# Two graph aggregation layers, each with residual and layer norm

A Trainium2 kernel in raw Bass, and a series of changes to it. Each change is traced through the code, then its result is given.

The kernel walks 32 blocks of 512 adjacency rows: blocks 0 to 15 are layer 0 and blocks 16 to 31 are layer 1. Sync loads adjacency chunks into the four slots of `ring`. For each of 33 groups per block, the tensor engine transposes its part of the chunk into `turn_ps`, the scalar and vector engines split it into `a_hi` and `a_lo`, and the tensor engine accumulates the products in `acc`. While block `blk` runs, block `blk - 1` is finished: `evict` copies `acc` to `acc_sb`, `fold` writes `epi`, and the vector engine and gpsimd do the residual and layer norm; in layer 0, `turn_x1`, `project` and `scale_h` also prepare `rhs1`. Counting semaphores such as `turned`, `lo_made`, `multiplied` and `acc_out` order the engines, with wait values computed from the block and group numbers.

## The reference

~~~python
import numpy as np
import jax
import jax.numpy as jnp
def _softmax(x, axis=-1):
    return jax.nn.softmax(x, axis=axis)
def _gelu(x):
    return jax.nn.gelu(x, approximate=True)
def _silu(x):
    return jax.nn.silu(x)
def _sigmoid(x):
    return jax.nn.sigmoid(x)
def _layernorm(x, axis=-1, eps=1e-05):
    m = jnp.mean(x, axis=axis, keepdims=True)
    v = jnp.var(x, axis=axis, keepdims=True)
    return (x - m) / jnp.sqrt(v + eps)
def _scatter_add(tgt, idx, src, axis=0):
    return tgt.at[idx].add(src)
def _segment_sum(src, seg, n):
    return jax.ops.segment_sum(src, seg, n)
kernel_name = 'mk_adj_resnorm_d2_adj_r2_586d00'
def setup_inputs(seed: int=0):
    np.random.seed(seed)
    _w = jnp.asarray
    def _rec_inputs():
        import jax
        import jax.numpy as jnp
        _gk = jax.random.key(seed)
        x = -0.000929 + 1 * jax.random.normal(jax.random.fold_in(_gk, 1), (8192, 64), jnp.float32)
        _w = (1.0 + jnp.arange(8192, dtype=jnp.float32)) ** (-0.5)
        _w = _w / _w.mean()
        _pij = jnp.clip(0.000244141 * _w[:, None] * _w[None, :], 0.0, 1.0)
        _a = jax.random.uniform(jax.random.fold_in(_gk, 2), (8192, 8192)) < _pij
        _a = jnp.logical_or(_a, jnp.eye(8192, dtype=bool))
        _af = _a.astype(jnp.float32)
        _af = _af * jax.random.uniform(jax.random.fold_in(_gk, 3), (8192, 8192), jnp.float32, 0.05, 1)
        adj = _af
        return (x, adj)
    x, adj = _rec_inputs()
    def _L0_gnn_setup():
        import jax, jax.numpy as jnp
        import numpy as np
        P_DROP = 0.1
        key = jax.random.key(seed)
        k1, k2, k3 = jax.random.split(key, 3)
        N, D = (8192, 64)
        x = jax.random.normal(k1, (N, D), dtype=jnp.float32)
        adj = jax.random.uniform(k2, (N, N), dtype=jnp.float32)
        u = jax.random.uniform(k3, (N, D), dtype=jnp.float32)
        return {'x': x, 'adj': adj, 'u': u}
    _L0_gnn_all = _L0_gnn_setup()
    _L0_gnn_in = {k: v for k, v in _L0_gnn_all.items() if k in ('u',)}
    del _L0_gnn_all
    def _L1_gnn_setup():
        import jax, jax.numpy as jnp
        import numpy as np
        N = 5000
        DIN = 64
        DOUT = 64
        key = jax.random.key(seed)
        kx, ka, kw = jax.random.split(key, 3)
        x = jax.random.normal(kx, (N, DIN), dtype=jnp.float32)
        u = jax.random.uniform(ka, (N, N), dtype=jnp.float32)
        adj = (u < 0.01).astype(jnp.float32)
        adj = jnp.maximum(adj, adj.T) * (1.0 - jnp.eye(N, dtype=jnp.float32))
        W = jax.random.normal(kw, (DIN, DOUT), dtype=jnp.float32) * (1.0 / np.sqrt(DIN))
        b = jnp.zeros((DOUT,), dtype=jnp.float32)
        return {'x': x, 'adj_matrix': adj, 'W': W, 'b': b}
    _L1_gnn_all = _L1_gnn_setup()
    _L1_gnn_in = {k: v for k, v in _L1_gnn_all.items() if k in ('W', 'b')}
    del _L1_gnn_all
    return {'x': x, 'adj': adj, 'L0_gnn_u': _L0_gnn_in['u'], 'L1_gnn_W': _L1_gnn_in['W'], 'L1_gnn_b': _L1_gnn_in['b']}
def reference(x, adj, L0_gnn_u, L1_gnn_W, L1_gnn_b):
    import jax
    import jax.numpy as jnp
    def _L0_gnn_ref(x, adj, u):
        import jax, jax.numpy as jnp
        import numpy as np
        P_DROP = 0.1
        keep = (u >= P_DROP).astype(x.dtype)
        x_drop = x * keep / (1.0 - P_DROP)
        return jnp.matmul(adj, x_drop)
    def _L1_gnn_ref(x, adj_matrix, W, b):
        import jax, jax.numpy as jnp
        import numpy as np
        N = 5000
        DIN = 64
        DOUT = 64
        n = adj_matrix.shape[0]
        a = adj_matrix + jnp.eye(n, dtype=adj_matrix.dtype)
        degree = jnp.sum(a, axis=1)
        d_is = jnp.power(degree, -0.5)
        d_is = jnp.where(jnp.isinf(d_is), 0.0, d_is)
        a_norm = d_is[:, None] * a * d_is[None, :]
        h = x @ W + b
        out = jnp.maximum(a_norm @ h, 0.0)
        return out
    x = _layernorm(x + _L0_gnn_ref(x, adj, L0_gnn_u), axis=-1)
    x = _layernorm(x + _L1_gnn_ref(x, adj, L1_gnn_W, L1_gnn_b), axis=-1)
    return x
_drawn_inputs = setup_inputs
def setup_inputs(seed=0):
    import zlib
    import numpy as np
    out = dict(_drawn_inputs(seed))
    spreads = {'L1_gnn_b': (0.0, 0.1)}
    factors = {}
    for name, (base, spread) in spreads.items():
        noise = np.random.default_rng([zlib.crc32(name.encode()), seed]).standard_normal(out[name].shape)
        drawn = base * np.exp(spread * noise) if base else spread * noise
        out[name] = jnp.asarray(drawn.astype(out[name].dtype))
    for name, factor in factors.items():
        out[name] = (out[name] * factor).astype(out[name].dtype)
    return out
~~~

## The kernel

This version passes the check below.

~~~python
import concourse.bass as bass
from concourse import mybir
from contextlib import ExitStack
import numpy as np
def two_layer_graph_resnorm(nc, x, adj, u, w, b, out):
    fp32 = mybir.dt.float32
    fp32r = mybir.dt.float32r
    ALU = mybir.AluOpType
    ACT = mybir.ActivationFunctionType
    AX = mybir.AxisListType
    P = 128
    N, D = x.shape
    KEEP_FROM = 0.1
    UNDROP = float(np.float32(1.0) / np.float32(0.9))
    EPS = 1e-5
    ROWS = 512
    BLOCKS = N // ROWS
    LAST = 2 * BLOCKS - 1
    S = ROWS // P
    KT = N // P
    CHUNK = 1024
    CHUNKS = N // CHUNK
    SLOTS = 4
    PER_SLOT = CHUNKS // SLOTS
    KC = CHUNK // P
    GROUPS = [[0], [1]] + [[k, k + 1] for k in range(2, KT, 2)]
    NG = len(GROUPS)
    BUFS = 3
    assert NG % BUFS == 0
    FOLD_AT, TURN_AT, PROJECT_AT = 4, 16, 21
    EVICT_AT = 2
    PREP = 8
    PT = KT // PREP
    x_rows = x.rearrange("(t p) d -> p t d", p=P)
    u_rows = u.rearrange("(t p) d -> p t d", p=P)
    ctx = ExitStack()
    with ctx:
        def sb(name, shape, dt=fp32):
            return ctx.enter_context(nc.sbuf_tensor(name, shape, dt))
        def ps(name, shape, dt=fp32):
            return ctx.enter_context(nc.psum_tensor(name, shape, dt))
        def sem(name):
            return ctx.enter_context(nc.semaphore(name))
        ring = sb("adj_ring", [P, SLOTS, S, CHUNK])
        rhs0 = sb("rhs_layer0", [P, KT, 2 * D], fp32r)
        rhs1 = sb("rhs_layer1", [P, KT, 2 * D], fp32r)
        rhs1_f = rhs1[:].bitcast(fp32)
        xt = sb("x_table", [P, KT, D])
        drop = sb("x_dropped", [P, KT, D])
        a_hi = sb("adj_hi", [P, BUFS, 2, ROWS], fp32r)
        a_hi_f = a_hi[:].bitcast(fp32)
        a_lo = sb("adj_lo", [P, BUFS, 2, ROWS], fp32r)
        acc_sb = sb("acc_sb", [P, ROWS])
        ident = sb("ident", [P, P])
        fold0 = sb("fold0", [P, D + 1])
        fold1 = sb("fold1", [P, D])
        wb = sb("w_and_b", [D + 1, D])
        pre = sb("pre_norm", [P, S, D])
        cen = sb("centred", [P, S, D])
        sq = sb("squared", [P, S, D])
        normed = sb("normed", [P, S, D])
        hd = sb("h_scaled", [P, S, D])
        x1T = sb("x1_turned", [D + 1, ROWS])
        d_all = sb("d_table", [P, KT])
        rsum, mean, vsum, var, rstd, deg, iszero, degs, dpow, nonzero, dnow = (
            sb(n, [P, S]) for n in ("rsum", "mean", "vsum", "var", "rstd", "deg", "iszero", "degs", "dpow",
                                    "nonzero", "dnow"))
        minus_half, per_column, eps = (sb(n, [P, S]) for n in ("minus_half", "per_column", "eps"))
        turn_ps = [ps(f"turned{i}", [P, 2, ROWS]) for i in range(BUFS)]
        acc = ps("acc", [P, ROWS])
        epi = ps("epi", [P, ROWS])
        z0 = epi[:, 0:S * (D + 1)].rearrange("p (s d) -> p s d", s=S)
        z1 = epi[:, 0:S * D].rearrange("p (s d) -> p s d", s=S)
        x_in = [sem(f"x_in{i}") for i in range(PREP)]
        w_in = sem("w_in")
        adj_in = [sem(f"adj_in{i}") for i in range(SLOTS)]
        out_stored = sem("out_stored")
        consts_made = sem("consts_made")
        ones_made = sem("ones_made")
        drop_made = sem("drop_made")
        rhs0_hi = sem("rhs0_hi")
        rhs0_lo = sem("rhs0_lo")
        turned = sem("turned")
        hi_made = sem("hi_made")
        lo_made = sem("lo_made")
        multiplied = sem("multiplied")
        acc_out = sem("acc_out")
        folded = sem("folded")
        pre_made = sem("pre_made")
        sums_made = sem("sums_made")
        cen_made = sem("cen_made")
        vsums_made = sem("vsums_made")
        normed_made = sem("normed_made")
        x1_turned = sem("x1_turned")
        x1T_made = sem("x1T_made")
        projected = sem("projected")
        d_made = sem("d_made")
        hd_made = sem("hd_made")
        rhs1_hi = sem("rhs1_hi")
        rhs1_made = sem("rhs1_made")
        scaled = sem("scaled")
        relu_made = sem("relu_made")
        x1_kept = sem("x1_kept")
        pool_step = sem("pool_step")
        def blocks(eng, body):
            body(0, 0, None)
            with eng.Fori(1, BLOCKS) as i:
                body(i, 0, 0)
            body(BLOCKS, 1, 0)
            with eng.Fori(BLOCKS + 1, LAST) as i:
                body(i, 1, 1)
            body(LAST, 1, 1)
        block = ctx.enter_context(nc.Block())
        @block.sync
        def _(sp):
            def load_adj(blk, layer, c):
                row0 = (blk - layer * BLOCKS) * ROWS
                src = adj[bass.ds(row0, ROWS), c * CHUNK:(c + 1) * CHUNK].rearrange("(s p) j -> p s j", p=P)
                sp.dma_start(ring[:, c % SLOTS, :, :], src).then_inc(adj_in[c % SLOTS], 16)
            def groups_through(c):
                return next(g for g, ks in enumerate(GROUPS) if ks[-1] == (c + 1) * KC - 1) + 1
            def body(blk, layer, before):
                for c in range(CHUNKS):
                    if c >= SLOTS:
                        sp.wait_ge(turned, blk * NG + groups_through(c - SLOTS))
                    elif before is not None:
                        sp.wait_ge(turned, (blk - 1) * NG + groups_through(c - SLOTS + CHUNKS))
                    load_adj(blk, layer, c)
                    if c == CHUNKS - 1 and layer == 1 and before == 1:
                        store(blk - 1)
            def store(blk):
                sp.wait_ge(normed_made, blk + 1)
                row0 = (blk - BLOCKS) * ROWS
                sp.dma_start(out[bass.ds(row0, ROWS), :].rearrange("(s p) d -> p s d", p=P),
                             normed[:]).then_inc(out_stored, 16)
            for i in range(PREP):
                piece = slice(i * PT, (i + 1) * PT)
                sp.dma_start(xt[:, piece, :], x_rows[:, piece, :]).then_inc(x_in[i], 16)
                sp.dma_start(drop[:, piece, :], u_rows[:, piece, :]).then_inc(x_in[i], 16)
                if i == 0:
                    load_adj(0, 0, 0)
            sp.dma_start(wb[0:D, :], w).then_inc(w_in, 16)
            sp.dma_start(wb[D:D + 1, :], b.rearrange("(o d) -> o d", o=1)).then_inc(w_in, 16)
            for c in range(1, CHUNKS):
                if c >= SLOTS:
                    sp.wait_ge(turned, groups_through(c - SLOTS))
                load_adj(0, 0, c)
            with sp.Fori(1, BLOCKS) as i:
                body(i, 0, 0)
            body(BLOCKS, 1, 0)
            with sp.Fori(BLOCKS + 1, LAST) as i:
                body(i, 1, 1)
            body(LAST, 1, 1)
            store(LAST)
            sp.wait_ge(out_stored, 16 * BLOCKS)
        @block.tensor
        def _(pe):
            def turn(blk, g):
                k0, k1 = GROUPS[g][0], GROUPS[g][-1]
                if k0 % KC == 0:
                    c = k0 // KC
                    pe.wait_ge(adj_in[c % SLOTS], (blk * PER_SLOT + c // SLOTS + 1) * 16)
                for k in range(k0, k1 + 1):
                    col = (k % KC) * P
                    for s in range(S):
                        last = nc.tensor.transpose(turn_ps[g % BUFS][:, k - k0, s * P:(s + 1) * P],
                                                   ring[:, (k // KC) % SLOTS, s, col:col + P], ident[:])
                last.then_inc(turned, 1)
            def multiply(blk, layer, g):
                rhs = rhs1 if layer else rhs0
                pe.wait_ge(lo_made, blk * NG + g + 1)
                ks = GROUPS[g]
                for n, k in enumerate(ks):
                    for part in (a_hi, a_lo):
                        last = nc.tensor.matmul(acc[:], rhs[:, k, :], part[:, g % BUFS, n, :],
                                                start=(k == 0 and part is a_hi),
                                                stop=(k == KT - 1 and part is a_lo))
                last.then_inc(multiplied, 1)
            def fold(blk, layer):
                f = fold1 if layer else fold0
                width = D if layer else D + 1
                pe.wait_ge(acc_out, blk + 1)
                for s in range(S):
                    last = nc.tensor.matmul(epi[:, s * width:(s + 1) * width], acc_sb[:, s * P:(s + 1) * P], f[:],
                                            start=True, stop=True)
                last.then_inc(folded, 1)
            def turn_x1(blk):
                for s in range(S):
                    last = nc.tensor.transpose(epi[0:D, s * P:(s + 1) * P], normed[:, s, :], ident[:])
                last.then_inc(x1_turned, 1)
            def project(blk):
                pe.wait_ge(x1T_made, blk + 1)
                for s in range(S):
                    last = nc.tensor.matmul(epi[:, s * D:(s + 1) * D], x1T[:, s * P:(s + 1) * P], wb[:],
                                            start=True, stop=True)
                last.then_inc(projected, 1)
            pe.wait_ge(ones_made, 1)
            pe.wait_ge(consts_made, 4)
            pe.wait_ge(w_in, 32)
            turn(0, 0)
            turn(0, 1)
            def body(blk, layer, before):
                for g in range(NG):
                    if g + 2 < NG:
                        turn(blk, g + 2)
                    elif not (isinstance(blk, int) and blk == LAST):
                        turn(blk + 1, g + 2 - NG)
                    if before is None and GROUPS[g][0] % PT == 0:
                        pe.wait_ge(rhs0_lo, GROUPS[g][0] // PT + 1)
                    if before is not None and g == 0:
                        pe.wait_ge(acc_out, blk)
                        if layer == 1 and before == 0:
                            pe.wait_ge(rhs1_made, BLOCKS - 1)
                    if layer == 1 and before == 0 and GROUPS[g][0] == KT - S:
                        pe.wait_ge(rhs1_made, BLOCKS)
                    if before == 0 and g == TURN_AT:
                        pe.wait_ge(normed_made, blk)
                    multiply(blk, layer, g)
                    if before is None:
                        continue
                    if g == FOLD_AT:
                        if before == 0:
                            if not (isinstance(blk, int) and blk == 1):
                                pe.wait_ge(hd_made, blk - 1)
                        else:
                            pe.wait_ge(pre_made, blk - 1)
                        fold(blk - 1, before)
                    if before == 0 and g == TURN_AT:
                        turn_x1(blk - 1)
                    if before == 0 and g == PROJECT_AT:
                        project(blk - 1)
            blocks(pe, body)
            pe.wait_ge(pre_made, LAST)
            fold(LAST, 1)
        @block.scalar
        def _(act):
            def evict(blk):
                act.wait_ge(multiplied, (blk + 1) * NG)
                if not (isinstance(blk, int) and blk == 0):
                    act.wait_ge(folded, blk)
                nc.scalar.activation(acc_sb[:], acc[:], ACT.Copy).then_inc(acc_out, 1)
            def body(blk, layer, before):
                for g in range(NG):
                    n = len(GROUPS[g])
                    if before is not None and g == EVICT_AT:
                        evict(blk - 1)
                    act.wait_ge(turned, blk * NG + g + 1)
                    if g >= BUFS:
                        act.wait_ge(multiplied, blk * NG + g - BUFS + 1)
                    elif before is not None:
                        act.wait_ge(multiplied, (blk - 1) * NG + g - BUFS + NG + 1)
                    nc.scalar.activation(a_hi[:, g % BUFS, 0:n, :], turn_ps[g % BUFS][:, 0:n, :],
                                         ACT.Copy).then_inc(hi_made, 1)
                    if before == 0 and g == TURN_AT + 1:
                        act.wait_ge(x1_turned, blk)
                        nc.scalar.activation(x1T[0:D, :], epi[0:D, :], ACT.Copy).then_inc(x1T_made, 1)
                    if before == 0 and g == PROJECT_AT + 2:
                        act.wait_ge(hd_made, blk)
                        nc.scalar.activation(rhs1[:, bass.ds((blk - 1) * S, S), 0:D], hd[:],
                                             ACT.Copy).then_inc(rhs1_hi, 1)
            for i in range(PREP):
                piece = slice(i * PT, (i + 1) * PT)
                act.wait_ge(drop_made, 3 * (i + 1))
                nc.scalar.activation(rhs0[:, piece, 0:D - 1], drop[:, piece, 0:D - 1], ACT.Copy).then_inc(rhs0_hi, 1)
            blocks(act, body)
            evict(LAST)
        @block.vector
        def _(dve):
            def split_lo(blk, g):
                n = len(GROUPS[g])
                dve.wait_ge(hi_made, blk * NG + g + 1)
                nc.vector.tensor_tensor(a_lo[:, g % BUFS, 0:n, :], turn_ps[g % BUFS][:, 0:n, :],
                                        a_hi_f[:, g % BUFS, 0:n, :], ALU.subtract).then_inc(lo_made, 1)
            def residual(blk, layer):
                tiles = bass.ds((blk - layer * BLOCKS) * S, S)
                dve.wait_ge(folded, blk + 1)
                if layer == 0:
                    nc.vector.tensor_scalar(deg[:], z0[:, :, D], 1.0, None, ALU.add)
                    nc.vector.tensor_scalar(iszero[:], z0[:, :, D], 1.0, 0.0, ALU.add, ALU.is_equal)
                    nc.vector.tensor_scalar(nonzero[:], z0[:, :, D], 1.0, 0.0, ALU.add, ALU.not_equal)
                    nc.vector.tensor_tensor(pre[:], z0[:, :, 0:D], xt[:, tiles, :], ALU.add).then_inc(pre_made, 1)
                else:
                    nc.vector.tensor_tensor(pre[:], z1[:], rhs1_f[:, tiles, 0:D], ALU.add).then_inc(pre_made, 1)
            def relu_residual(blk):
                dve.wait_ge(scaled, blk - BLOCKS + 1)
                nc.vector.scalar_tensor_tensor(pre[:], pre[:], 0.0, xt[:, bass.ds((blk - BLOCKS) * S, S), :],
                                               ALU.max, ALU.add).then_inc(relu_made, 1)
                dve.wait_ge(relu_made, blk - BLOCKS + 1)
            def sums(blk, layer):
                if layer == 0:
                    dve.wait_ge(pre_made, blk + 1)
                else:
                    relu_residual(blk)
                nc.vector.tensor_reduce(rsum[:], pre[:], AX.X, ALU.add).then_inc(sums_made, 1)
            def square_sums(blk, layer):
                dve.wait_ge(cen_made, blk + 1)
                nc.vector.tensor_reduce(vsum[:], sq[:], AX.X, ALU.add).then_inc(vsums_made, 1)
            def scale_h(blk):
                dve.wait_ge(projected, blk + 1)
                dve.wait_ge(d_made, blk + 1)
                nc.vector.tensor_tensor(hd[:], z1[:], dnow[:].unsqueeze(2).to_broadcast([P, S, D]),
                                        ALU.mult).then_inc(hd_made, 1)
            def rhs1_lo_part(blk):
                tiles = bass.ds(blk * S, S)
                dve.wait_ge(rhs1_hi, blk + 1)
                nc.vector.tensor_tensor(rhs1[:, tiles, D:2 * D], hd[:], rhs1_f[:, tiles, 0:D],
                                        ALU.subtract).then_inc(rhs1_made, 1)
            def body(blk, layer, before):
                for g in range(NG):
                    split_lo(blk, g)
                    if before is None:
                        continue
                    if g == FOLD_AT + 1:
                        residual(blk - 1, before)
                        if before == 0:
                            sums(blk - 1, 0)
                    if before == 1 and g == FOLD_AT + 4:
                        sums(blk - 1, 1)
                    if g == FOLD_AT + 7:
                        square_sums(blk - 1, before)
                    if before == 0 and g == PROJECT_AT + 1:
                        scale_h(blk - 1)
                    if before == 0 and g == PROJECT_AT + 3:
                        rhs1_lo_part(blk - 1)
            nc.vector.memset(x1T[D:D + 1, :], 1.0).then_inc(ones_made, 1)
            nc.vector.memset(rhs0[:, :, D - 1:D].bitcast(fp32), 1.0)
            nc.vector.memset(rhs0[:, :, 2 * D - 1:2 * D].bitcast(fp32), 0.0)
            step = 0
            for i in range(PREP):
                piece = slice(i * PT, (i + 1) * PT)
                dve.wait_ge(x_in[i], 32)
                nc.vector.scalar_tensor_tensor(drop[:, piece, :], drop[:, piece, :], KEEP_FROM, xt[:, piece, :],
                                               ALU.is_ge, ALU.mult).then_inc(drop_made, 1)
                step += 1
                dve.wait_ge(drop_made, step)
                nc.vector.tensor_scalar(drop[:, piece, :], drop[:, piece, :], UNDROP, None,
                                        ALU.mult).then_inc(drop_made, 1)
                step += 1
                dve.wait_ge(drop_made, step)
                nc.vector.tensor_tensor(drop[:, piece, 0:D - 1], drop[:, piece, 0:D - 1],
                                        drop[:, piece, D - 1:D].to_broadcast([P, PT, D - 1]),
                                        ALU.subtract).then_inc(drop_made, 1)
                step += 1
                dve.wait_ge(rhs0_hi, i + 1)
                nc.vector.tensor_tensor(rhs0[:, piece, D:2 * D - 1], drop[:, piece, 0:D - 1],
                                        rhs0[:, piece, 0:D - 1].bitcast(fp32), ALU.subtract).then_inc(rhs0_lo, 1)
            blocks(dve, body)
            residual(LAST, 1)
            sums(LAST, 1)
            square_sums(LAST, 1)
        @block.gpsimd
        def _(pool):
            def diagonal(t, cols, off):
                return nc.gpsimd.affine_select(out=t[:, 0:cols], in_=t[:, 0:cols], compare_op=ALU.not_equal,
                                               fill=1.0, base=-off, pattern=[[-1, cols]], channel_multiplier=1)
            nc.gpsimd.memset(minus_half[:], -0.5)
            nc.gpsimd.memset(per_column[:], 1.0 / D)
            nc.gpsimd.memset(eps[:], EPS)
            nc.gpsimd.memset(ident[:], 0.0)
            nc.gpsimd.memset(fold0[:], 0.0)
            nc.gpsimd.memset(fold1[:], 0.0).then_inc(consts_made, 1)
            pool.wait_ge(consts_made, 1)
            diagonal(ident, P, 0)
            diagonal(fold0, D - 1, 0)
            diagonal(fold1, D, 0).then_inc(consts_made, 1)
            pool.wait_ge(consts_made, 2)
            diagonal(fold0, D - 1, D)
            diagonal(fold1, D, D)
            last_col = fold0[:, D:D + 1]
            nc.gpsimd.affine_select(out=last_col, in_=last_col, compare_op=ALU.not_equal, fill=1.0,
                                    base=-(D - 1), pattern=[[-1, 1]], channel_multiplier=1).then_inc(consts_made, 1)
            pool.wait_ge(consts_made, 3)
            nc.gpsimd.affine_select(out=last_col, in_=last_col, compare_op=ALU.not_equal, fill=1.0,
                                    base=-(2 * D - 1), pattern=[[-1, 1]], channel_multiplier=1).then_inc(consts_made, 1)
            def wide(t):
                return t[:].unsqueeze(2).to_broadcast([P, S, D])
            STEPS = (8, 6)
            def finish(blk, layer):
                i = blk - layer * BLOCKS
                tiles = bass.ds(i * S, S)
                base = i * STEPS[layer] + layer * BLOCKS * STEPS[0]
                done = [0]
                def step(ins):
                    ins.then_inc(pool_step, 1)
                    done[0] += 1
                    pool.wait_ge(pool_step, base + done[0])
                if layer == 1:
                    pool.wait_ge(pre_made, blk + 1)
                    nc.gpsimd.tensor_tensor(pre[:], pre[:], rhs1_f[:, tiles, D:2 * D], ALU.add)
                    step(nc.gpsimd.tensor_copy(dnow[:], d_all[:, tiles]))
                    nc.gpsimd.tensor_tensor(pre[:], pre[:], wide(dnow), ALU.mult).then_inc(scaled, 1)
                pool.wait_ge(sums_made, blk + 1)
                step(nc.gpsimd.tensor_tensor(mean[:], rsum[:], per_column[:], ALU.mult))
                step(nc.gpsimd.tensor_tensor(cen[:], pre[:], wide(mean), ALU.subtract))
                nc.gpsimd.tensor_tensor(sq[:], cen[:], cen[:], ALU.mult).then_inc(cen_made, 1)
                if layer == 0:
                    step(nc.gpsimd.tensor_tensor(degs[:], deg[:], iszero[:], ALU.add))
                    step(nc.gpsimd.tensor_tensor(dpow[:], degs[:], minus_half[:], ALU.pow))
                    step(nc.gpsimd.tensor_tensor(dnow[:], dpow[:], nonzero[:], ALU.mult))
                    nc.gpsimd.tensor_copy(d_all[:, tiles], dnow[:]).then_inc(d_made, 1)
                pool.wait_ge(vsums_made, blk + 1)
                step(nc.gpsimd.tensor_tensor(var[:], vsum[:], per_column[:], ALU.mult))
                step(nc.gpsimd.tensor_tensor(var[:], var[:], eps[:], ALU.add))
                step(nc.gpsimd.tensor_tensor(rstd[:], var[:], minus_half[:], ALU.pow))
                if layer == 1 and not (isinstance(blk, int) and blk == BLOCKS):
                    pool.wait_ge(out_stored, 16 * (blk - BLOCKS))
                nc.gpsimd.tensor_tensor(normed[:], cen[:], wide(rstd), ALU.mult).then_inc(normed_made, 1)
                if layer == 0:
                    pool.wait_ge(normed_made, blk + 1)
                    nc.gpsimd.tensor_copy(xt[:, tiles, :], normed[:]).then_inc(x1_kept, 1)
            with pool.Fori(0, BLOCKS) as i:
                finish(i, 0)
            finish(BLOCKS, 1)
            with pool.Fori(BLOCKS + 1, LAST + 1) as i:
                finish(i, 1)
_INS = ['x', 'adj', 'L0_gnn_u', 'L1_gnn_W', 'L1_gnn_b']
def kernel(**inputs):
    import numpy as _np
    import concourse.bacc as _bacc
    from concourse import mybir as _mybir
    from concourse.bass_utils import run_bass_kernel_spmd as _run
    nc = _bacc.Bacc("TRN2", target_bir_lowering=False, num_devices=1)
    arrays, args = {}, []
    for name in _INS:
        a = _np.ascontiguousarray(inputs[name])
        arrays[f"in_{name}_dram"] = a
        args.append(nc.dram_tensor(f"in_{name}_dram", a.shape, _mybir.dt.from_np(a.dtype), kind="ExternalInput").ap())
    shape = inputs['x'].shape
    out = nc.dram_tensor("out_0_dram", shape, _mybir.dt.float32, kind="ExternalOutput").ap()
    two_layer_graph_resnorm(nc, *args, out)
    r = _run(nc, [arrays], core_ids=[0])
    return r.results[0]["out_0_dram"]
~~~

## The check

Each version is built for the chip and then run in the instruction-level simulator with its race detector on. The run must end, and the outputs must be finite and agree with the reference within bounds. A version can fail by a data race (a PSUM bank conflict among them), a semaphore race, a deadlock, NaN or inf, wrong values, a read of memory that it has not written, or a refusal by the build. The simulator fills memory that was never written with NaN and refuses most reads of bytes that still belong to an earlier tile.

## Change 1, to the kernel above

~~~diff
--- before.py
+++ after.py
@@ -194,7 +194,6 @@
                     last = nc.tensor.matmul(epi[:, s * D:(s + 1) * D], x1T[:, s * P:(s + 1) * P], wb[:],
                                             start=True, stop=True)
                 last.then_inc(projected, 1)
-            pe.wait_ge(ones_made, 1)
             pe.wait_ge(consts_made, 4)
             pe.wait_ge(w_in, 32)
             turn(0, 0)
@@ -219,18 +218,12 @@
                     if before is None:
                         continue
                     if g == FOLD_AT:
-                        if before == 0:
-                            if not (isinstance(blk, int) and blk == 1):
-                                pe.wait_ge(hd_made, blk - 1)
-                        else:
-                            pe.wait_ge(pre_made, blk - 1)
                         fold(blk - 1, before)
                     if before == 0 and g == TURN_AT:
                         turn_x1(blk - 1)
                     if before == 0 and g == PROJECT_AT:
                         project(blk - 1)
             blocks(pe, body)
-            pe.wait_ge(pre_made, LAST)
             fold(LAST, 1)
         @block.scalar
         def _(act):
~~~

The change removes the tensor engine's start-up wait on `ones_made`, its waits on `hd_made` or `pre_made` before each `fold` in the loop, and its wait on `pre_made` before the last `fold`. Two things are to be checked: whether every vector read of `epi` finishes before the next `fold` overwrites it, and whether the ones row of `x1T` is written before `project` first reads it.

At g = 4 the tensor engine calls `multiply(blk, layer, g)` before `fold(blk - 1, before)`, and that multiply waits for `lo_made` at `blk * 33 + 5`. The vector engine issues the matching `split_lo` only after passing every wait of body `blk - 1`. In a body with `before == 0`, `rhs1_lo_part` waits for `rhs1_hi`, which the scalar engine gives only after `hd_made`, so `scale_h` is done with `epi`. With `before == 1`, `relu_residual` waits for `scaled`, which gpsimd gives only after `pre_made`, so `residual` is done. The last fold follows a multiply that waits for 1056, and `relu_residual(30)`, with its wait for `scaled` at 15, precedes that count. Every read ends before the overwrite.

The memset of `x1T[D:D + 1, :]` starts in quadrant 2, and the next vector memset, on `rhs0`, in quadrant 0. By the Trainium skill (PSUM — Partial Sum Buffer), the vector engine's queue is strict FIFO, so an increment on a later vector compute instruction covers this memset too. `split_lo(0, 0)` queues behind both, and `multiply(0, 0, 0)` waits for it. The first `project` comes in body 1, so the ones are there.

Verdict: it passes the check.

Result: the version passed the check.

## Change 2, to the kernel above

~~~diff
--- before.py
+++ after.py
@@ -230,7 +230,6 @@
                     if before == 0 and g == PROJECT_AT:
                         project(blk - 1)
             blocks(pe, body)
-            pe.wait_ge(pre_made, LAST)
             fold(LAST, 1)
         @block.scalar
         def _(act):
~~~

The change removes the tensor engine's wait on `pre_made` between the end of its block loops and the last call, `fold(LAST, 1)`. Two things are to be checked: whether `residual` of block `LAST - 1` has finished reading `epi` through `z1` before that `fold` overwrites it, and whether that `fold` reads `acc_sb` only after `evict(LAST)` has filled it.

`residual(30, 1)` runs in the vector engine's body 31 at g = 5 and increments `pre_made` to 31 with the instruction that reads `z1`. At g = 8 the same body calls `sums(30, 1)`, whose `relu_residual` waits for `scaled` at 30 - 16 + 1 = 15. Gpsimd increments `scaled` for block 30 only after its own `pool.wait_ge(pre_made, blk + 1)`, that is 31. So no vector instruction after g = 8 issues until the `epi` read is complete. `split_lo(31, 32)` is one of those, and the tensor engine's `multiply(31, 1, 32)` waits for `lo_made` at 31 * 33 + 33 = 1056 before the program reaches `fold(LAST, 1)`. The read precedes the overwrite.

`fold` opens with `pe.wait_ge(acc_out, blk + 1)`, which is 32 here. Bodies 1 to 31 of the scalar engine evict blocks 0 to 30, giving 31 increments, and `evict(LAST)` after the loops gives the 32nd, attached to the copy that fills `acc_sb`. That copy itself waits for `multiplied` at 1056, so it holds block 31's full sum when the fold reads it.

Verdict: it passes the check.

Result: the version passed the check.

## Change 3, on top of change 1

~~~diff
--- before.py
+++ after.py
@@ -194,6 +194,7 @@
                     last = nc.tensor.matmul(epi[:, s * D:(s + 1) * D], x1T[:, s * P:(s + 1) * P], wb[:],
                                             start=True, stop=True)
                 last.then_inc(projected, 1)
+            pe.wait_ge(ones_made, 1)
             pe.wait_ge(consts_made, 4)
             pe.wait_ge(w_in, 32)
             turn(0, 0)
@@ -229,8 +230,6 @@
         def _(act):
             def evict(blk):
                 act.wait_ge(multiplied, (blk + 1) * NG)
-                if not (isinstance(blk, int) and blk == 0):
-                    act.wait_ge(folded, blk)
                 nc.scalar.activation(acc_sb[:], acc[:], ACT.Copy).then_inc(acc_out, 1)
             def body(blk, layer, before):
                 for g in range(NG):
@@ -349,6 +348,7 @@
             nc.gpsimd.memset(minus_half[:], -0.5)
             nc.gpsimd.memset(per_column[:], 1.0 / D)
             nc.gpsimd.memset(eps[:], EPS)
+            nc.gpsimd.memset(x1T[D:D + 1, :], 1.0)
             nc.gpsimd.memset(ident[:], 0.0)
             nc.gpsimd.memset(fold0[:], 0.0)
             nc.gpsimd.memset(fold1[:], 0.0).then_inc(consts_made, 1)
~~~

The change restores the tensor engine's wait on `ones_made`, removes the wait on `folded` from `evict`, and adds a gpsimd memset of the last row of `x1T` to 1.0. Two things are to be checked: whether each `fold` finishes reading `acc_sb` before the next `evict` overwrites it, and whether the gpsimd and vector memsets of that `x1T` row are ordered against each other.

`evict(blk - 1)` waits for `multiplied` at `blk * 33`. The earlier fold is issued in body `blk - 1` behind group 4, so 28 groups follow it before that count, and matmuls complete in program order. `acc_sb` is read before it is overwritten.

The vector memset of the `x1T` row increments `ones_made`, for which only the tensor engine waits, and the gpsimd memset waits for nothing. These two writes are unordered: a second fault, though both store 1.0.

Another fault stands already when gpsimd issues the new memset, before that memset writes the row. Directly in front is `nc.gpsimd.memset(eps[:], EPS)`, over 128 partitions, whose share 64-79 belongs to Q7 core 4. The new memset has one channel starting at partition 64; the split counts from there, so core 0 serves it. The first `pool.wait_ge` comes only after the `fold1` memset. By the Trainium skill (GPSIMD Engine Reference), a core starts the next instruction once its own share is finished, while others still write. Core 0 can thus write in partitions 64-79 while core 4 is writing `eps` there: a race between two cores, although the tiles differ.

Verdict: it fails with a data race.

Result: the version failed with a data race.

~~~text
RaceCondition: Serialization hazard (Pool instruction with Q7 core 4 writing SBUF partitions 64-79 then Pool instruction with Q7 core 0 writing SBUF partitions 64-79): the earlier instruction is Pool instruction #7 and engine Pool is only synchronized with Pool instructions through #4 when the current instruction issues; two Q7 cores both reading, or both writing, the same 16 SBUF partitions at the same time can corrupt data and hang the Pool engine (seen on trn2 hardware). Make the Pool engine wait for the earlier instruction's completion before it issues the current one.
Earlier instruction:
I-4015 :  PL Memset out=[dt.float32@eps_set:[[4, 128], [1, 4]]] mode=Const constant=925353388 
Current instruction:
I-4016 :  PL Memset out=[dt.float32@x1_turned_set+32768:[[512, 1], [1, 512]]] mode=Const constant=1065353216 
~~~

## Change 4, on top of change 1

~~~diff
--- before.py
+++ after.py
@@ -194,6 +194,7 @@
                     last = nc.tensor.matmul(epi[:, s * D:(s + 1) * D], x1T[:, s * P:(s + 1) * P], wb[:],
                                             start=True, stop=True)
                 last.then_inc(projected, 1)
+            pe.wait_ge(ones_made, 1)
             pe.wait_ge(consts_made, 4)
             pe.wait_ge(w_in, 32)
             turn(0, 0)
@@ -224,6 +225,7 @@
                     if before == 0 and g == PROJECT_AT:
                         project(blk - 1)
             blocks(pe, body)
+            pe.wait_ge(pre_made, LAST)
             fold(LAST, 1)
         @block.scalar
         def _(act):
~~~

The change restores the tensor engine's start-up wait on `ones_made` and its wait on `pre_made` before `fold(LAST, 1)`, leaving the folds in the loop without a wait on `hd_made` or `pre_made`. Two things are to be checked: whether `scale_h` and `residual` finish reading `epi` before the next `fold` in the loop overwrites it, and whether `pre_made` can reach `LAST` before `fold(LAST, 1)` runs.

Each fold in the loop is called after `multiply(blk, layer, 4)`, which waits for `lo_made` at `blk * 33 + 5`. For `blk` 2 to 17 the reader to clear is `scale_h(blk - 2)`, at g = 22 of body `blk - 1`. At g = 24 the vector engine then waits in `rhs1_lo_part` for `rhs1_hi` at `blk - 1`, and the scalar engine raises that only after `hd_made` has reached `blk - 1`. For `blk` 18 to 31 the reader is `residual(blk - 2, 1)` at g = 5; at g = 8 `relu_residual` waits for `scaled`, which gpsimd raises only after `pre_made` at `blk - 1`. The `split_lo` that completes the count issues behind these waits, so `epi` has been read.

`pre_made` rises once per `residual`, and bodies 1 to 31 call it for blocks 0 to 30: 31 increments, equal to `LAST`. The last of them needs `folded` at 31, which `fold(30, 1)` supplies in body 31 at g = 4. Of the residuals, `residual(LAST, 1)` alone needs the final fold, and it is the 32nd increment. The wait closes no circle, and `fold(LAST, 1)` runs.

Verdict: it passes the check.

Result: the version passed the check.
